# A change to a kernel

A Trainium2 kernel in raw Bass. Each change is traced through the code before it is run; then its result is given, and at the end why.

## The inputs

From the reference program:

~~~python
kernel_name = 'mk_conv_seq_d2_conv_nchw32_r4_f5168c'
~~~

The reference program's inputs, by name, type and shape:

~~~text
x: float32 [16, 32, 32, 32]
L0_conv_w1: float32 [32, 32, 3, 3]
L0_conv_b1: float32 [32]
L0_conv_w2: float32 [32, 64, 3, 3]
L0_conv_b2: float32 [32]
L0_conv_w3: float32 [32, 96, 3, 3]
L0_conv_b3: float32 [32]
L0_conv_w4: float32 [32, 128, 3, 3]
L0_conv_b4: float32 [32]
L0_conv_w5: float32 [32, 160, 3, 3]
L0_conv_b5: float32 [32]
L0_conv_w6: float32 [32, 160, 3, 3]
L0_conv_b6: float32 [32]
L0_conv_H: float32 [32, 32]
L1_conv_w1: float32 [192, 32, 1, 1]
L1_conv_w2: float32 [192, 1, 3, 3]
L1_conv_w3: float32 [32, 192, 1, 1]
~~~

## The kernel

This version passes the check below. Parts that the changes do not touch are left out, as marked.

~~~python
import numpy as np
import concourse.bass as bass
from concourse import mybir
from contextlib import ExitStack
F32 = mybir.dt.float32
F32R = mybir.dt.float32r
F16 = mybir.dt.float16
BF16 = mybir.dt.bfloat16
ALU = mybir.AluOpType
ACT = mybir.ActivationFunctionType
AX = mybir.AxisListType
B, C, S = 16, 32, 32
PX = S * S
NP = 128
PAIRS = B // 2
BATCH = 4
NB = B // BATCH
# ... lines 18 to 22 left out
MAGIC = 12582912.0
# ... lines 24 to 27 left out
ROWS = 8
RUN = 2 * S
PITCH = RUN + 8
DSZ = ROWS * PITCH
HALO = PITCH
OWN_T, OWN_T2, HALO_M2, HALO_P4 = 0, 32, 64, 96
PH = S // 2
# ... lines 35 to 44 left out
def by_rows(pixels):
    return pixels.rearrange("p (a l b) -> p a b l", l=S, b=2)
# ... lines 47 to 52 left out
def dense_block(nc, x_res, x_pads, x_mix, w_conv, bias, w_mix, h_cols, h_rows, b6, w_int, ident_in, keep):
    with ExitStack() as ctx:
        def sb(name, shape, dt=F32):
            return ctx.enter_context(nc.sbuf_tensor(name, shape, dt))
        def sem(name):
            return ctx.enter_context(nc.semaphore(name))
        NM = 6
        ALONE = (2, 5)
        w_raw = sb("w_raw", [NP, NM, 3 * NP])
        w_hl = sb("w_hl", [NP, 2, NM, 3, NP], F32R)
        mix_hl = sb("mix_hl", [NP, 2, MIX], F32R)
        mix4_hl = sb("mix4_hl", [96, MIX], F32R)
        hc = sb("hc", [NP, 3, S])
        hr = sb("hr", [96, S])
        bias_sb = sb("bias_sb", [NP, 4])
        b6_sb = sb("b6_sb", [NP, 1])
        ident, ones = keep.ident, keep.ones
        w2_sum = sb("w2_sum", [NP, NG])
        stat, top, top_d, inv = sb("stat", [NP, 3]), sb("top", [3, 1]), sb("top_d", [3, 3]), sb("inv", [NP, 3])
# ... lines 72 to 77 stand in the diff
        Y = sb("Y", [NP, 2, 8, MIX])
        mix_raw = Y[:, 0, 0:2]
        Zt = sb("Zt", [96, 2, PX])
        St = sb("St", [NP, 2, PX // 4])
        xb = [sb(f"xb{p}", [NP, 2, PX // 4]) for p in range(2)]
        sums_ps = ctx.enter_context(nc.psum_tensor("sums_ps", [NP, 4, HALF], F32))
        mix_ps = ctx.enter_context(nc.psum_tensor("mix_ps", [NP, 4, HALF], F32))
        w_in = [sem(f"w_in{n}") for n in range(NM)]
        mix_in, h_in, c_in = sem("mix_in"), sem("h_in"), sem("c_in")
        w_hi, w_ready = sem("w_hi"), sem("w_ready")
        zeroed, fields_zeroed, ones_set = sem("zeroed"), sem("fields_zeroed"), sem("ones_set")
        w_quantised = sem("w_quantised")
        x_in = [[sem(f"x_in{p}{u}") for u in range(2)] for p in range(2)]
# ... lines 91 to 102 stand in the diff
        y_done, y_out = sem("y_done"), sem("y_out")
        s1_begun, s1_done, zt_done = sem("s1_begun"), sem("s1_done"), sem("zt_done")
        s3_done, st_done, sum_done = sem("s3_done"), sem("st_done"), sem("sum_done")
        xb_in = [sem(f"xb_in{p}") for p in range(2)]
        mx_done = sem("mx_done")
        int_in, id_in, stat_ready, stat_turned = sem("int_in"), sem("id_in"), sem("stat_ready"), sem("stat_turned")
        top_ready, spread, chain = sem("top_ready"), sem("spread"), sem("chain")
        scales_ready = sem("scales_ready")
        def steps(eng, step):
            step(0, 0, -1)
            step(1, 1, 0)
            step(2, 0, 0)
            with eng.Fori(0, 2) as k:
                step(k * 2 + 3, 1, k + 1)
# ... lines 117 to 122 stand in the diff
            return conv_sums(s, u)[64:NP, (f - 1) // 2, :]
        def side_sums(s, u, f):
            if f == 4:
                return conv_sums(s, u)[:, 0, :]
            return sums_ps[:, 2 * u + 1, :] if is_first(s) else mix_ps[:, u, :]
        def banks(p, u):
            return sums_ps if not u and is_before_last(p) else mix_ps
        def is_first(s):
            return isinstance(s, int) and s == 0
        def has_finish(s):
            return not (isinstance(s, int) and s < 2)
        def is_second(s):
            return isinstance(s, int) and s == 1
        def is_last(s):
            return isinstance(s, int) and s == PAIRS
        def is_before_last(s):
            return isinstance(s, int) and s == PAIRS - 1
        def mixed(p, u):
            at = 0 if is_before_last(p) else PX // 4 * u
            return banks(p, u)[0:96, :, at:at + PX // 4] if is_before_last(p) else mix_ps[0:96, :, at:at + PX // 4]
        def no_next(s):
            return isinstance(s, int) and s >= PAIRS - 1
        block = ctx.enter_context(nc.Block())
        @block.sync
        def _(sp):
            def load_x(s, p):
                for u in range(2):
                    sp.dma_start(x_own[p][u][:].rearrange("c a n -> c (a n)"),
                                 x_pads[s * 2 + u]).then_inc(x_in[p][u], 16)
            def halos(s, f, u):
                sp.wait_ge(own_ready[u], s * 3 + f)
# ... lines 154 to 170 stand in the diff
            sp.dma_start(bias_sb[:], bias).then_inc(c_in, 16)
            for n in range(1, NM):
                sp.dma_start(w_raw[:, n, :], w_conv[:, n, :]).then_inc(w_in[n], 16)
            sp.dma_start(hc[:].rearrange("p d l -> p (d l)"), h_cols).then_inc(h_in, 16)
            sp.dma_start(hr[:], h_rows).then_inc(h_in, 16)
            sp.dma_start(mix_raw.rearrange("p k m -> p (k m)"), w_mix).then_inc(mix_in, 16)
            sp.dma_start(b6_sb[:], b6).then_inc(c_in, 16)
            sp.dma_start(ident[:], ident_in).then_inc(id_in, 16)
            def step(s, odd, batch):
                p = s - 1
                if is_last(s):
                    return
                if not no_next(s):
                    if not is_first(s):
                        for u in range(2):
                            sp.wait_ge(x_split[u], s)
                    load_x(s + 1, 1 - odd)
# ... lines 188 to 191 left out
                if is_first(s):
                    sp.wait_ge(w_ready, NM)
                    sp.dma_start(w_raw[:].rearrange("p n m -> p (n m)")[:, 0:W2], w_int).then_inc(int_in, 16)
# ... lines 195 to 202 left out
                sp.wait_ge(mx_done, p + GRANT)
                sp.dma_start(xb[odd][:].rearrange("p u n -> p (u n)"), x_res[s]).then_inc(xb_in[odd], 16)
            steps(sp, step)
        @block.gpsimd
        def _(pool):
            nc.gpsimd.memset(keep.magic[:], IN_BF16)
            nc.gpsimd.memset(keep.fields[:], 0.0).then_inc(fields_zeroed, 1)
            nc.gpsimd.memset(keep.minus_zero[:], -ZERO)
            nc.gpsimd.memset(keep.zero_pt[:], ZERO)
            nc.gpsimd.memset(keep.c2_most[:], 0.0)
            pool.wait_ge(w_quantised, 1)
            w_q = keep.w_q
            for g in range(NG):
                values = w_q[:, W3:WX].rearrange("p (g t) -> p g t", t=16)[:, g, :]
                nc.gpsimd.tensor_tensor(
                    out=keep.diag[:, g], in0=keep.blocks[:].unsqueeze(1).broadcast_to([NP, 16, C]),
                    in1=values.unsqueeze(2).broadcast_to([NP, 16, C]), op=ALU.mult)
            w3 = w_q[:, W1:W3].rearrange("p (g m) -> p g m", m=NP)
            for half in (0, 64):
                nc.gpsimd.tensor_copy(keep.w3_swap[:, :, half:half + 64], w3[:, :, 64 - half:NP - half])
# ... lines 223 to 254 stand in the diff
            def high_4(s, u):
                act.wait_ge(added[u], s * 2 + 2)
                if not is_first(s):
# ... lines 258 to 269 stand in the diff
                n = p * 2 + u
                act.wait_ge(s1_done, p + GRANT)
                for g in groups:
                    act.wait_ge(y_done, n * 8 + g + 1)
                    nc.scalar.activation(Y[:, u, g], banks(p, u)[:, g % 4, 0:MIX], ACT.Copy).then_inc(y_out, 1)
            def high_x(s, odd, turn, us=(0, 1)):
                for u in us:
                    act.wait_ge(x_in[odd][u], turn * 16)
                    if not is_first(s):
                        act.wait_ge(x_used[u], s)
                    nc.scalar.activation(D[0][u][:, 0],
                                         x_own[odd][u][:], ACT.Copy)\
                        .then_inc(x_hi[u], 1)
            def high_w(n):
                act.wait_ge(w_in[n], 16)
                nc.scalar.activation(w_hl[:, 0, n].rearrange("p d m -> p (d m)"), w_raw[:, n, :],
                                     ACT.Copy).then_inc(w_hi, 1)
            def high_mix():
                act.wait_ge(mix_in, 16)
                nc.scalar.activation(mix_hl[:, 0], mix_raw[:, 0], ACT.Copy).then_inc(w_hi, 1)
                nc.scalar.activation(mix4_hl[:], mix_raw[0:96, 1], ACT.Copy).then_inc(w_hi, 1)
            high_x(0, 0, 1, (0,))
            high_w(0)
            high_x(0, 0, 1, (1,))
            high_w(1)
            high_w(2)
            act.wait_ge(c_in, 16)
            def step(s, odd, batch):
                p = s - 1
                if is_last(s):
                    take_mix(p, 0, range(4))
                    copy_4(1)
                    take_mix(p, 0, range(4, 8))
# ... lines 303 to 329 stand in the diff
                if not is_before_last(s):
                    copy_4(1)
            steps(act, step)
            act.wait_ge(sum_done, 2 * PAIRS - 2)
            for q in range(4):
                nc.scalar.activation(fields_phase(keep, NB - 1, 0, q), values_phase(keep, NB - 1, 0, q), ACT.Copy)
        @block.vector
# ... lines 337 to 360 stand in the diff
                add_second(s, f, u)
            def low_x(s, odd, u):
                dve.wait_ge(x_hi[u], s + 1)
                nc.vector.tensor_tensor(
                    out=D[0][u][:, 1], in0=x_own[odd][u][:],
                    in1=D[0][u][:, 0].bitcast(F32), op=ALU.subtract).then_inc(x_split[u], 1)
            def low_f(s, u):
                dve.wait_ge(f_hi[u], s + 1)
                nc.vector.scalar_tensor_tensor(out=F_hl[u][:, 1], in0=F[u][:], scalar=0.0,
                                               in1=F_hl[u][:, 0].bitcast(F32), op0=ALU.max,
                                               op1=ALU.subtract).then_inc(f_lo[u], 1)
            def low_4(s, u):
                dve.wait_ge(x4_hi[u], s + 1)
# ... lines 374 to 380 stand in the diff
                n = p * 2 + u
                dve.wait_ge(s1_done, p + (1 + GRANT + (u if is_before_last(p) else 0)))
                dve.wait_ge(s3_done, n + (GRANT - 1))
                nc.vector.transpose(
                    Zt[:, u, :].rearrange("p (o l) -> p o l", l=S),
                    mixed(p, u).rearrange("p j (g o) -> p o g j", o=C)).then_inc(zt_done, 1)
            def turn_back(p, u):
                dve.wait_ge(s3_done, p * 2 + u + (1 + GRANT))
                nc.vector.transpose(
                    St[:, u].rearrange("p (l i) -> p l i", i=C),
                    banks(p, u)[:, 2 + u, 0:PX // 4].rearrange("p (o l) -> p l o", o=C)).then_inc(st_done, 1)
            def add_up(p, u, odd, batch):
                m, pair = 2 * (1 - odd) + u, 1 - odd
                if u == 0:
                    dve.wait_ge(c_in, 32)
                    dve.wait_ge(xb_in[pair], (batch + 1) * 16)
# ... lines 397 to 399 left out
                for pi in range(2):
                    for a in range(2):
                        k = slice(64 * a, 64 * a + 64)
                        last = nc.vector.scalar_tensor_tensor(
                            out=keep.values[64 * pi:64 * pi + 64, batch, m, PH // 2 * a:PH // 2 * (a + 1), :],
                            in0=st[k, pi], scalar=b6_sb[k], in1=xt[k, pi], op0=ALU.add, op1=ALU.add)
                last.then_inc(sum_done, 1)
# ... lines 407 to 419 left out
            done = [0]
            def link(ins):
                done[0] += 1
                ins.then_inc(chain, 1)
                dve.wait_ge(chain, done[0])
# ... lines 425 to 442 left out
            def quantise_weights():
                w = w_raw[:].rearrange("p n m -> p (n m)")
                for n, (a, b) in enumerate(((0, W1), (W3, W2), (W1, W3))):
                    last = nc.vector.tensor_scalar(w[:, a:b], w[:, a:b], inv[:, n:n + 1], MAGIC,
                                                   ALU.mult, ALU.add)
                link(last)
                link(nc.vector.tensor_scalar(keep.w_q[:], w[:, 0:W2], MAGIC, None, ALU.subtract))
                w_q = keep.w_q
                link(nc.vector.tensor_reduce(w2_sum[:], w_q[:, WX:W2].rearrange("p (g t) -> p g t", t=9),
                                             AX.X, ALU.add))
                nc.vector.tensor_scalar(keep.w2_bias[:], w2_sum[:], -ZERO, None, ALU.mult)
                with nc.allow_low_precision("sums of at most 42, exact in bfloat16"):
                    nc.vector.tensor_reduce(keep.w3_sum[:], w_q[:, W1:W3].rearrange("p (g m) -> p m g", m=NP),
                                            AX.X, ALU.add)
                for q in range(4):
                    last = nc.vector.tensor_copy(keep.blocks[32 * q:32 * q + 32],
                                                 ident[32 * q:32 * q + 32, 32 * q:32 * q + 32])
                last.then_inc(w_quantised, 1)
            def clear_pads(f):
                for u in range(2):
                    d = D[f][u][:].bitcast(F32)
                    flat = d.rearrange("p h a n -> p h (a n)")
                    nc.vector.memset(d[0:64, :, :, 0:4], 0.0)
                    nc.vector.memset(d[0:64, :, :, PITCH - 4:PITCH], 0.0)
                    nc.vector.memset(flat[HALO_M2:HALO_M2 + 32, :, 0:HALO], 0.0)
# ... lines 468 to 477 stand in the diff
            nc.vector.memset(ones[:], 1.0).then_inc(ones_set, 1)
            clear_pads(1)
            low_w(0)
            low_x(0, 0, 0)
            low_x(0, 0, 1)
            low_w(1)
            low_w(2)
            clear_pads(2)
            clear_pads(3)
            dve.wait_ge(zeroed, 6)
            def low_mix():
                dve.wait_ge(w_hi, NM + 2)
                nc.vector.tensor_tensor(out=mix_hl[:, 1], in0=mix_raw[:, 0], in1=mix_hl[:, 0].bitcast(F32),
                                        op=ALU.subtract).then_inc(w_ready, 1)
                nc.vector.tensor_tensor(out=mix4_hl[64:96], in0=mix_raw[64:96, 1],
                                        in1=mix4_hl[64:96].bitcast(F32), op=ALU.subtract).then_inc(w_ready, 1)
            def step(s, odd, batch):
                p = s - 1
                before = 1 - odd, batch - odd
                if is_last(s):
                    turn_s1(p - 1, 1)
                    turn_back(p - 1, 0)
                    turn_back(p - 1, 1)
                    add_up(p - 1, 0, *before)
                    add_up(p - 1, 1, *before)
                    turn_s1(p, 0)
                    largest(p - 1, *before)
                    turn_back(p, 0)
                    add_up(p, 0, odd, batch)
                    largest_last(0)
                    turn_s1(p, 1)
                    turn_back(p, 1)
                    add_up(p, 1, odd, batch)
                    largest_last(1)
# ... lines 512 to 518 stand in the diff
                    for n in range(3, NM):
                        low_w(n)
# ... lines 521 to 529 stand in the diff
                if not no_next(s):
                    low_x(s + 1, 1 - odd, 0)
                    low_x(s + 1, 1 - odd, 1)
                if has_finish(s):
                    add_up(p - 1, 0, *before)
                if is_first(s):
                    weight_peaks()
                split(s, 3, 0)
                split(s, 3, 1)
                if is_first(s):
                    top_weights()
                if is_second(s):
                    quantise_weights()
                    dve.wait_ge(fields_zeroed, 1)
                if has_finish(s):
                    add_up(p - 1, 1, *before)
                    largest(p - 1, *before)
                    into_fields(*before)
                low_f(s, 0)
                low_f(s, 1)
                if is_first(s):
                    weight_scales()
# ... lines 552 to 558 stand in the diff
        @block.tensor
        def _(pe):
            pe.sem_inc(s3_done, GRANT)
            pe.sem_inc(s1_done, GRANT)
            def conv(s, u, f, n, bank, start):
                for d in range(3):
                    for h, (wp, xp) in enumerate(((0, 0), (0, 1), (1, 0))):
                        last = nc.tensor.matmul(conv_sums(s, u)[:, bank, :], w_hl[:, wp, n, d, :],
                                                D[f][u][:, xp, :, 4 * d:4 * d + RUN],
                                                start=start and d == 0 and h == 0,
                                                stop=d == 2 and h == 2, skip_group_check=True)
                return last
            def weights(s, n):
                if is_first(s):
                    pe.wait_ge(w_ready, n)
            def turn_peaks():
                pe.wait_ge(id_in, 16)
                pe.wait_ge(stat_ready, 1)
                pe.wait_ge(added[0], 1)
                nc.tensor.transpose(sums_ps[0:3, 1, 0:NP], stat[:], ident[:]).then_inc(stat_turned, 1)
            def spread_weights():
                pe.wait_ge(top_ready, 1)
                pe.wait_ge(added[1], 1)
                nc.tensor.matmul(sums_ps[:, 3, HALF - 3:HALF], ones[0:3, :], top_d[:], start=True, stop=True)\
                    .then_inc(spread, 1)
            def transform_ready():
                pe.wait_ge(h_in, 32)
                pe.wait_ge(w_ready, NM + 2)
            def conv0(s, u):
                pe.wait_ge(x_split[u], s + 1)
                if not is_first(s) and not is_second(s):
                    pe.wait_ge(added[u], s * 2)
                weights(s, 1)
                conv(s, u, 0, 0, 0, True).then_inc(conv0_done[u], 1)
            def conv0_on(s, u):
                weights(s, 2)
# ... lines 595 to 608 stand in the diff
                if not is_first(s):
                    pe.wait_ge(y_out, (s - 1) * 16 + (5 + u))
                conv_alone(s, u, 2, 2)
            def conv1(s, u):
                weights(s, 4)
                conv(s, u, 1, 3, 1, False)
            def conv2(s, u):
                pe.wait_ge(halo_in[2][u], (s + 1) * 32)
                weights(s, 5)
                conv(s, u, 2, 4, 1, False).then_inc(conv_done[u], 1)
            def conv3(s, u):
                pe.wait_ge(halo_in[3][u], (s + 1) * 32)
                conv_alone(s, u, 4, 5)
            def mix_ready(p, u):
                pe.wait_ge(f_lo[u], p + 1)
                if banks(p, u) is not sums_ps:
                    for done in (zt_done, st_done) if u else (zt_done,):
                        pe.wait_ge(done, p * 2 + GRANT)
            def mix_x4_ready(p, u):
                pe.wait_ge(x4_lo[u], p + 1)
                pe.wait_ge(x4_copied[u], p + 1)
            def mix_rows(p, u, g):
                h, k = g // 4, slice(NP * (g % 4), NP * (g % 4) + NP)
                if g >= 4:
                    pe.wait_ge(y_out, (p * 2 + u) * 8 + (g - 3))
                elif banks(p, u) is sums_ps and g % 2 == 0:
                    pe.wait_ge(added[g // 2], 2 * PAIRS)
                y = banks(p, u)[:, g % 4, 0:MIX]
                for n, (wp, xp) in enumerate(((0, 0), (0, 1), (1, 0))):
                    nc.tensor.matmul(y, F_hl[u][:, xp, h, k], mix_hl[:, wp],
                                     start=n == 0, stop=False, skip_group_check=True)
            def mix_x4(p, u, g):
                nc.tensor.matmul(banks(p, u)[:, g % 4, 0:MIX], X4[u][:, g // 4, NP * (g % 4):NP * (g % 4) + NP],
                                 mix4_hl[:], start=False, stop=True, skip_group_check=True).then_inc(y_done, 1)
# ... lines 643 to 648 left out
            def stage1(p, *us):
# ... lines 650 to 652 left out
                for d in range(3):
                    for j in range(4):
                        k = slice(32 * j, 32 * j + 32)
                        for dy in range(3):
                            at = 96 * d + 32 * dy
                            y = Y[k, us[0]:us[-1] + 1, :, at:at + 32].rearrange("k u g o -> k (u g) o")
                            last = nc.tensor.matmul(out[32 * dy:32 * dy + 32, j, 0:PX // 4 * len(us)], hc[k, d], y,
                                                    start=d == 0, stop=d == 2, skip_group_check=True)
                last.then_inc(s1_done, 1)
            def stage3(p, u):
                pe.wait_ge(zt_done, p * 2 + (u + 1 + GRANT))
                zt = Zt[:, u, :].rearrange("p (o q l) -> p q o l", q=4, o=C)
                for q in range(4):
                    last = nc.tensor.matmul(banks(p, u)[32 * q:32 * q + 32, 2 + u, 0:PX // 4], hr[:], zt[:, q],
                                            start=True, stop=True, skip_group_check=True)
                last.then_inc(s3_done, 1)
            def step(s, odd, batch):
                p = s - 1
                dct = not is_first(s)
# ... lines 672 to 698 left out
                if is_first(s):
# ... lines 700 to 705 left out
                else:
                    if is_second(s):
# ... lines 708 to 711 left out
                        for u in range(2):
                            pe.wait_ge(added[u], 2)
# ... lines 714 to 729 left out
                if is_first(s):
# ... lines 731 to 744 left out
def quantised_block(nc, out, keep):
# ... lines 746 to 748 left out
    with ExitStack() as ctx:
        def sb(name, shape, dt=F32):
            return ctx.enter_context(nc.sbuf_tensor("q_" + name, shape, dt))
        def sem(name):
            return ctx.enter_context(nc.semaphore("q_" + name))
# ... lines 754 to 760 left out
        I = sb("I", [NP, NG, NB, SLOT], F16)
# ... lines 762 to 768 left out
        ps = ctx.enter_context(nc.psum_tensor("ps", [NP, 8, HALF], F32))
# ... lines 770 to 787 left out
        def _(sp):
            for b in range(NB):
                for h in range(2):
                    sp.wait_ge(c3_out, 2 * b + h + 1)
                    at = slice(HALF * h, HALF * h + HALF)
                    sp.dma_start(out[b, :, at], res[:, b % 2, at]).then_inc(stored[b % 2][h], 16)
            for n in range(2):
                for h in range(2):
                    sp.wait_ge(stored[n][h], 16 * NB // 2)
        @block.scalar
        def _(act):
            act.sem_inc(c1_out, GRANT)
            act.sem_inc(c2_out, GRANT)
            for q in range(4):
                last = nc.scalar.activation(fields_phase(keep, NB - 1, 2, q), values_phase(keep, NB - 1, 2, q),
                                            ACT.Copy)
            last.then_inc(fields_ready, 1)
            act.wait_ge(fields_ready, 1)
            act.wait_ge(scale_ready, 1)
            nc.scalar.activation(xq[:, NB - 1, :], fields[:, NB - 1], ACT.Identity,
                                 bias=keep.magic[:], scale=sc[:, 0, 3:4]).then_inc(xq_act, 1)
            act.wait_ge(w1_bias_ready, 1)
            with act.Fori(0, NG // 2) as k:
                for j in C1_ACT:
                    act.wait_ge(c1_done, k * C1_TILES + (j + 1))
                    if j in C1_OFFSET:
                        nc.scalar.activation(c1_tile(by_two, k, j), c1_slot(ps, j), ACT.Relu).then_inc(c1_out, 1)
                    else:
                        nc.scalar.activation(c1_tile(by_two, k, j), c1_slot(ps, j), ACT.Relu,
                                             bias=w1_bias[:, bass.ts(k * 2 + c1_group(j), 1)]).then_inc(c1_out, 1)
            act.wait_ge(scale_ready, 2)
            with act.Fori(0, NG) as g:
                for b in range(NB):
                    act.wait_ge(c2_done, g * NB + (b + 1))
                    nc.scalar.activation(I[:, g, b, 0:PX], ps[:, 2 * b:2 * b + 2].rearrange("p k n -> p (k n)"),
                                         ACT.Relu, bias=keep.w2_bias[:, bass.ts(g, 1)]).then_inc(c2_out, 1)
            act.wait_ge(scale_ready, 3)
            for b in range(NB):
                mine = slice(5 if b == 0 else 4, NG)
                nc.scalar.activation(Iq[:, mine, b, 0:PX], I[:, mine, b, 0:PX], ACT.Identity, bias=zero_pt[:],
                                     scale=sc[:, 2, 3:4]).then_inc(q3_act, 1)
        @block.vector
        def _(dve):
# ... lines 831 to 833 left out
            done = [0]
            def link(ins):
                done[0] += 1
                ins.then_inc(chain, 1)
                dve.wait_ge(chain, done[0])
# ... lines 839 to 931 left out
            def add_result(b):
                for h in range(2):
# ... lines 934 to 936 left out
                    at = slice(HALF * h, HALF * h + HALF)
# ... lines 938 to 941 left out
            for b in range(NB):
                mine = slice(0, 5 if b == 0 else 4)
# ... lines 944 to 949 left out
        def _(pe):
# ... lines 951 to 958 left out
            def keep_busy(count, bank=5):
                for _ in range(count):
                    nc.tensor.matmul(ps[:, bank], w_q[:, 0:NP], w_q[:, 0:HALF], start=True, stop=True)
            def sum_w1():
                for g in range(NG):
                    last = nc.tensor.matmul(ps[:, 5, g:g + 1], w_q[:, NP * g:NP * g + NP], minus_zero[:, 0:1],
                                            start=True, stop=True)
                last.then_inc(w1_summed, 1)
            spread_stat(0, between=sum_w1)
            pe.wait_ge(w1_bias_ready, 1)
            with pe.Fori(0, NG // 2) as k:
                for j in range(C1_TILES):
# ... lines 971 to 978 left out
                    for h in range(2):
# ... lines 980 to 983 left out
                        last = nc.tensor.matmul(c1_slot(ps, j)[:, h], w_q[:, bass.ts(k * 2 + par, NP)],
                                                x_low[:, at:at + CUT],
                                                start=j not in C1_OFFSET, stop=True)
                    last.then_inc(c1_done, 1)
# ... lines 988 to 1001 left out
            def c2_pair(g, two):
# ... lines 1003 to 1006 left out
                for n, quarter in enumerate(zip(*(c2_tile(row, col) for row in range(2) for col in range(2)))):
                    if n in C2_TURNS:
                        pe.wait_ge(c2_half, sets * 8 + C2_TURNS[n])
                    for row, col, b, h, pi, u, v, first, final in quarter:
                        rows = slice(64 * row, 64 * row + 64)
# ... lines 1012 to 1014 left out
                        last = nc.tensor.matmul(
# ... lines 1016 to 1018 left out
                            stop=final and row != b, skip_group_check=True)
                        if final and row == b:
                            last.then_inc(c2_half, 1)
                last.then_inc(c2_done, 2)
# ... lines 1023 to 1025 left out
            def zero_points(*banks):
                for bank in banks:
                    nc.tensor.matmul(ps[:, bank], keep.w3_sum[:], minus_zero[:], start=True, stop=False,
                                     skip_group_check=True)
# ... lines 1030 to 1044 left out
            for b in range(NB):
                pe.wait_ge(q3_ready, b + 1)
                pe.wait_ge(q3_act, b + 1)
                for h in range(2):
                    bank = ps[:, 2 * b + h]
                    for g in range(NG):
                        w3 = w3_swap[:, g] if b % 2 else w_q[:, W1 + NP * g:W1 + NP * g + NP]
                        last = nc.tensor.matmul(bank, w3,
                                                Iq[:, g, b, HALF * h:HALF * h + HALF], start=False,
                                                stop=g == NG - 1, skip_group_check=True)
                    last.then_inc(c3_done, 1)
# ... lines 1056 to 1076 left out
def program(nc, x_res, x_pads, x_mix, w_conv, bias, w_mix, h_cols, h_rows, b6, w_int, ident, out):
    keep = Kept()
    with ExitStack() as ctx:
        def sb(name, shape, dt=F32):
            return ctx.enter_context(nc.sbuf_tensor(name, shape, dt))
        keep.fields = sb("fields", [NP, NB, SLOT])
        keep.values = sb("values", [NP, NB, BATCH, PH, PH])
        keep.mx = sb("mx", [NP, PAIRS + 1])
        keep.ident, keep.ones = sb("ident", [NP, NP]), sb("ones", [NP, NP])
        keep.magic = sb("magic", [NP, 1])
        keep.blocks = sb("blocks", [NP, C], BF16)
        keep.minus_zero, keep.zero_pt = sb("minus_zero", [NP, HALF], BF16), sb("zero_pt", [NP, 1])
        keep.c2_most = sb("c2_most", [NP, 2, PX], F16)
        keep.w3_swap = sb("w3_swap", [NP, NG, NP], BF16)
        keep.diag = sb("diag", [NP, NG, 16, C], BF16)
        keep.w2_bias = sb("w2_bias", [NP, NG])
        keep.w3_sum = sb("w3_sum", [NP, NP], BF16)
        keep.w_scale = sb("w_scale", [NP, 3])
        keep.w_q = sb("w_q", [NP, W2], BF16)
        dense_block(nc, x_res, x_pads, x_mix, w_conv, bias, w_mix, h_cols, h_rows, b6, w_int, ident, keep)
# ... lines 1097 to 1103 stand in the diff
            if conv:
                w = f[f"L0_conv_w{conv}"][:, C * feature:C * feature + C]
                for q, u in enumerate((0, 1, -1, 2)):
                    for j in range(2):
                        if 0 <= u - j + 1 <= 2:
                            w_conv[q, :, n, :, h, j, :] = w[:, :, u - j + 1, :].transpose(1, 2, 0)
    x_pads = np.zeros((B, 4, C, ROWS, 2, S + 4), np.float32)
    for q, u in enumerate((0, 2, -2, 4)):
        for a, b in np.ndindex(8, 2):
            if 0 <= 4 * a + b + u < S:
                x_pads[:, q, :, a, b, 2:2 + S] = f["x"][:, :, 4 * a + b + u]
    x_pads = x_pads.transpose(0, 1, 2, 3, 5, 4)
    bias = np.stack([np.tile(f[f"L0_conv_b{n}"], 4) for n in range(1, 5)], 1)
    w6 = f["L0_conv_w6"].transpose(1, 3, 2, 0).reshape(5, C, MIX)
    w_mix = np.zeros((NP, 2, MIX), np.float32)
    w_mix[:, 0] = w6[0:4].reshape(NP, MIX)
    w_mix[0:96, 1] = np.tile(w6[4], (3, 1))
    x_mix = f["x"].reshape(B, C, 8, 2, 2, S).transpose(0, 1, 3, 2, 4, 5)
    H = f["L0_conv_H"]
    order = np.arange(S).reshape(2, PH // 2, 2).transpose(0, 2, 1).reshape(S)
    h_cols = np.zeros((4, S, 3, S), np.float32)
    h_rows = np.zeros((3, S, S), np.float32)
    for d in range(3):
        lo, hi = max(0, 1 - d), min(S, S + 1 - d)
        h_rows[d, :, lo:hi] = H.T[:, lo + d - 1:hi + d - 1]
    h_cols[:] = h_rows.transpose(1, 0, 2)[:, :, order]
    j = np.arange(S).reshape(8, 2, 2).transpose(1, 0, 2).reshape(S)
    h_rows = h_rows[:, j].reshape(3, S, PH, 2).transpose(0, 1, 3, 2)
# ... lines 1132 to 1147 left out
    return {
        "x_res": x_res.reshape(PAIRS, NP, 2 * PX // 4), "x_pads": x_pads.reshape(B, NP, DSZ), "w_conv": w_conv.reshape(NP, 6, 3 * NP), "bias": bias,
        "x_mix": x_mix.reshape(B, C, PX), "w_mix": w_mix.reshape(NP, 2 * MIX), "h_cols": h_cols.reshape(NP, 3 * S), "h_rows": h_rows.reshape(96, S),
# ... lines 1151 to 1153 left out
def kernel(**inputs):
# ... lines 1155 to 1165 left out
    return np.ascontiguousarray(got.transpose(0, 4, 3, 6, 1, 5, 2)).reshape(B, C, S, S)
~~~

## The check

Each version is built for the chip and then run in the instruction-level simulator with its race detector on. The run must end, and the outputs must be finite and agree with the reference within bounds. A version can fail by a data race, a semaphore race, a deadlock, NaN or inf, wrong values, a read of memory that it has not written, or a refusal by the build. The simulator fills memory that was never written with NaN and refuses most reads of bytes that still belong to an earlier tile.

## Change 1, to the kernel above

~~~diff
--- before.py
+++ after.py
@@ -72,6 +72,7 @@
         x_own = [[sb(f"x_own{p}{u}", [NP, ROWS, PITCH]) for u in range(2)] for p in range(2)]
         D = [[sb(f"D{f}{u}", [NP, 2, ROWS, PITCH], F32R) for u in range(2)] for f in range(4)]
         r = [sb(f"r{u}", [64, 8, 2, S]) for u in range(2)]
+        part = [sb(f"part{u}", [64, 8, 2, S]) for u in range(2)]
         F = [sb(f"F{u}", [NP, 2, HALF]) for u in range(2)]
         F_hl = [sb(f"F_hl{u}", [NP, 2, 2, HALF], F32R) for u in range(2)]
         X4 = [sb(f"X4{u}", [96, 2, HALF], F32R) for u in range(2)]
@@ -91,12 +92,13 @@
         x_hi = [sem(f"x_hi{u}") for u in range(2)]
         x_split = [sem(f"x_split{u}") for u in range(2)]
         x_used = [sem(f"x_used{u}") for u in range(2)]
-        f0_in, f_in, f_hi, f_lo, x4_hi, x4_lo, x4_copied = [[sem(f"{n}{u}") for u in range(2)] for n in (
-            "f0_in", "f_in", "f_hi", "f_lo", "x4_hi", "x4_lo", "x4_copied")]
+        f0_in, f_in, f2_in, f_hi, f_lo, x4_hi, x4_lo, x4_copied = [[sem(f"{n}{u}") for u in range(2)] for n in (
+            "f0_in", "f_in", "f2_in", "f_hi", "f_lo", "x4_hi", "x4_lo", "x4_copied")]
         halo_in = {f: [sem(f"halo_in{f}{u}") for u in range(2)] for f in range(1, 4)}
         conv0_done, conv_done = [[sem(f"{n}{u}") for u in range(2)] for n in ("conv0_done", "conv_done")]
         relu_done = [sem(f"relu_done{u}") for u in range(2)]
         hi_done = sem("hi_done")
+        high2_done = [sem(f"high2_done{u}") for u in range(2)]
         part_out, part_added, added = [[sem(f"{n}{u}") for u in range(2)]
                                        for n in ("part_out", "part_added", "added")]
         own_ready = [sem(f"own_ready{u}") for u in range(2)]
@@ -117,6 +119,8 @@
                 step(k * 2 + 4, 0, k + 1)
             step(7, 1, 3)
             step(8, 0, 3)
+        def own(f, u, h):
+            return D[f][u][0:64, h, :, 4:4 + RUN].rearrange("p a (l b) -> p a b l", b=2)
         def conv_sums(s, u):
             return (mix_ps if is_first(s) else sums_ps)[:, 2 * u:2 * u + 2]
         def own_sum(s, u, f):
@@ -154,17 +158,22 @@
                 flat = D[f][u][:].bitcast(F32).rearrange("p h a n -> p h (a n)")
                 sp.dma_start(flat[HALO_M2:HALO_M2 + 32, :, HALO:DSZ],
                              flat[OWN_T2:OWN_T2 + 32, :, 0:DSZ - HALO]).then_inc(halo_in[f][u], 16)
-                sp.dma_start(flat[HALO_P4:HALO_P4 + 32, :, 0:DSZ - HALO],
-                             flat[OWN_T:OWN_T + 32, :, HALO:DSZ]).then_inc(halo_in[f][u], 16)
+                if (f, u) != (2, 0):
+                    sp.dma_start(flat[HALO_P4:HALO_P4 + 32, :, 0:DSZ - HALO],
+                                 flat[OWN_T:OWN_T + 32, :, HALO:DSZ]).then_inc(halo_in[f][u], 16)
             def gather_x(s, u):
                 if not is_first(s):
                     sp.wait_ge(f_lo[u], s)
                 sp.dma_start(F[u][0:32].rearrange("p h n -> p (h n)"), x_mix[s * 2 + u]).then_inc(f0_in[u], 16)
             def gather(s, f, u):
-                sp.wait_ge(relu_done[u], s * 3 + f)
+                if f == 2:
+                    sp.wait_ge(added[u], s * 2 + 1)
+                else:
+                    sp.wait_ge(relu_done[u], s * 2 + (f + 1) // 2)
+                done, landed = (part[u], f2_in[u]) if f == 2 else (r[u], f_in[u])
                 for h in range(2):
                     sp.dma_start(F[u][32 * f:32 * f + 32, h],
-                                 r[u][32 * h:32 * h + 32].rearrange("p a b l -> p (a b l)")).then_inc(f_in[u], 16)
+                                 done[32 * h:32 * h + 32].rearrange("p a b l -> p (a b l)")).then_inc(landed, 16)
             sp.dma_start(x_own[0][0][:].rearrange("c a n -> c (a n)"), x_pads[0]).then_inc(x_in[0][0], 16)
             sp.dma_start(w_raw[:, 0, :], w_conv[:, 0, :]).then_inc(w_in[0], 16)
             sp.dma_start(x_own[0][1][:].rearrange("c a n -> c (a n)"), x_pads[1]).then_inc(x_in[0][1], 16)
@@ -223,32 +232,41 @@
         @block.scalar
         def _(act):
             def relu(s, f, u):
-                bank = (f - 1) // 2
-                if f == 2:
-                    act.wait_ge(added[u], s * 2 + 1)
-                    nc.scalar.activation(r[u][:], r[u][:], ACT.Relu).then_inc(relu_done[u], 1)
-                    return
                 if f == 1:
                     act.wait_ge(conv0_done[u], s + 1)
+                    if not is_first(s):
+                        act.wait_ge(own_ready[u], s * 3)
+                        act.wait_ge(f_in[u], s * 64)
                 else:
-                    act.wait_ge(conv_done[u], s * 5 + 3)
-                if f == 3:
-                    act.wait_ge(own_ready[u], s * 3 + 2)
-                    act.wait_ge(f_in[u], s * 96 + 64)
-                elif not is_first(s):
-                    act.wait_ge(x4_lo[u], s)
-                    act.wait_ge(x4_copied[u], s)
-                nc.scalar.activation(r[u][:], by_rows(conv_sums(s, u)[0:64, bank, :]),
+                    act.wait_ge(conv_done[u], s * 3 + 2)
+                    act.wait_ge(own_ready[u], s * 3 + 1)
+                    act.wait_ge(f_in[u], s * 64 + 32)
+                nc.scalar.activation(r[u][:], by_rows(conv_sums(s, u)[0:64, (f - 1) // 2, :]),
                                      ACT.Relu, bias=bias_sb[0:64, f - 1:f]).then_inc(relu_done[u], 1)
             def take_part(s, f, u):
-                act.wait_ge(conv_done[u], s * 5 + (1 if f == 2 else 4))
-                act.wait_ge(own_ready[u], s * 3 + f - 1)
-                act.wait_ge(f_in[u], s * 96 + 32 * (f - 1))
-                nc.scalar.activation(r[u][:], by_rows(own_sum(s, u, f)),
+                if f == 2:
+                    act.wait_ge(conv0_done[u], s + 1)
+                    if not is_first(s):
+                        act.wait_ge(x4_lo[u], s)
+                        act.wait_ge(x4_copied[u], s)
+                else:
+                    act.wait_ge(conv_done[u], s * 3 + 2)
+                    act.wait_ge(own_ready[u], s * 3 + 2)
+                    act.wait_ge(f2_in[u], s * 32 + 32)
+                nc.scalar.activation(part[u][:], by_rows(own_sum(s, u, f)),
                                      ACT.Identity, bias=bias_sb[64:NP, f - 1:f]).then_inc(part_out[u], 1)
+            def high_2(s, u):
+                act.wait_ge(added[u], s * 2 + 1)
+                nc.scalar.activation(own(2, u, 0), part[u][:], ACT.Relu).then_inc(high2_done[u], 1)
+            def halo_2(s):
+                act.wait_ge(own_ready[0], s * 3 + 2)
+                flat = D[2][0][:].bitcast(F32).rearrange("p h a n -> p h (a n)")
+                act.dma_start(flat[HALO_P4:HALO_P4 + 32, :, 0:DSZ - HALO],
+                              flat[OWN_T:OWN_T + 32, :, HALO:DSZ]).then_inc(halo_in[2][0], 16)
             def high_f(s, u):
                 act.wait_ge(f0_in[u], s * 16 + 16)
-                act.wait_ge(f_in[u], s * 96 + 96)
+                act.wait_ge(f_in[u], s * 64 + 64)
+                act.wait_ge(f2_in[u], s * 32 + 32)
                 if not is_first(s):
                     act.wait_ge(y_done, (s - 1) * 16 + 8 * (u + 1))
                 nc.scalar.activation(F_hl[u][:, 0], F[u][:], ACT.Relu).then_inc(f_hi[u], 1)
@@ -258,12 +276,12 @@
                     act.wait_ge(y_done, (s - 1) * 16 + 8 * (u + 1))
                 for h in range(2):
                     k = slice(32 * h, 32 * h + 32)
-                    last = nc.scalar.activation(X4[u][k, h], r[u][k].rearrange("p a b l -> p (a b l)"), ACT.Relu)
+                    last = nc.scalar.activation(X4[u][k, h], part[u][k].rearrange("p a b l -> p (a b l)"), ACT.Relu)
                 last.then_inc(x4_hi[u], 1)
             def copy_4(u):
                 for h in range(2):
                     k = slice(32 * h, 32 * h + 32)
-                    last = nc.scalar.activation(X4[u][64:96, h], r[u][k].rearrange("p a b l -> p (a b l)"),
+                    last = nc.scalar.activation(X4[u][64:96, h], part[u][k].rearrange("p a b l -> p (a b l)"),
                                                 ACT.Relu)
                 last.then_inc(x4_copied[u], 1)
             def take_mix(p, u, groups=range(8)):
@@ -303,27 +321,28 @@
                     take_mix(p, 1)
                     return
                 relu(s, 1, 0)
+                take_part(s, 2, 0)
                 relu(s, 1, 1)
+                take_part(s, 2, 1)
                 if is_first(s):
                     for n in range(3, NM):
                         high_w(n)
                     high_mix()
                 else:
                     take_mix(p, 0)
-                take_part(s, 2, 0)
-                take_part(s, 2, 1)
-                relu(s, 2, 0)
-                relu(s, 2, 1)
+                high_2(s, 0)
+                halo_2(s)
+                high_2(s, 1)
                 if not no_next(s):
                     high_x(s + 1, 1 - odd, batch + 2)
                 relu(s, 3, 0)
+                take_part(s, 4, 0)
                 relu(s, 3, 1)
                 if not is_first(s):
                     take_mix(p, 1)
+                take_part(s, 4, 1)
                 high_f(s, 0)
                 high_f(s, 1)
-                take_part(s, 4, 0)
-                take_part(s, 4, 1)
                 high_4(s, 0)
                 copy_4(0)
                 high_4(s, 1)
@@ -337,24 +356,29 @@
         def _(dve):
             for free in (zt_done, st_done, mx_done):
                 dve.sem_inc(free, GRANT)
-            def own(f, u, h):
-                return D[f][u][0:64, h, :, 4:4 + RUN].rearrange("p a (l b) -> p a b l", b=2)
             def split(s, f, u):
                 src = r[u][:]
-                dve.wait_ge(relu_done[u], s * 3 + f)
+                dve.wait_ge(relu_done[u], s * 2 + (f + 1) // 2)
                 high = own(f, u, 0)
                 nc.vector.tensor_copy(high, src).then_inc(hi_done, 1)
-                dve.wait_ge(hi_done, s * 6 + 2 * (f - 1) + u + 1)
+                dve.wait_ge(hi_done, s * 4 + f + u)
                 nc.vector.tensor_tensor(out=own(f, u, 1), in0=src, in1=high.bitcast(F32),
                                         op=ALU.subtract).then_inc(own_ready[u], 1)
+            def split_2(s, u):
+                dve.wait_ge(high2_done[u], s + 1)
+                for b in range(2):
+                    last = nc.vector.scalar_tensor_tensor(
+                        out=own(2, u, 1)[:, :, b, :], in0=part[u][:, :, b, :], scalar=0.0,
+                        in1=own(2, u, 0)[:, :, b, :].bitcast(F32), op0=ALU.max, op1=ALU.subtract)
+                last.then_inc(own_ready[u], 1)
             def add_first(s, f, u):
                 dve.wait_ge(part_out[u], s * 2 + f // 2)
-                dve.wait_ge(conv_done[u], s * 5 + (2 if f == 2 else 5))
-                nc.vector.tensor_tensor(out=r[u][:], in0=by_rows(side_sums(s, u, f))[64:NP], in1=r[u][:],
+                dve.wait_ge(conv_done[u], s * 3 + (1 if f == 2 else 3))
+                nc.vector.tensor_tensor(out=part[u][:], in0=by_rows(side_sums(s, u, f))[64:NP], in1=part[u][:],
                                         op=ALU.add).then_inc(part_added[u], 1)
             def add_second(s, f, u):
                 dve.wait_ge(part_added[u], s * 2 + f // 2)
-                nc.vector.tensor_tensor(out=r[u][:], in0=by_rows(side_sums(s, u, f))[0:64], in1=r[u][:],
+                nc.vector.tensor_tensor(out=part[u][:], in0=by_rows(side_sums(s, u, f))[0:64], in1=part[u][:],
                                         op=ALU.add).then_inc(added[u], 1)
             def add_parts(s, f, u):
                 add_first(s, f, u)
@@ -374,7 +398,7 @@
                 for h in range(2):
                     k, low = slice(32 * h, 32 * h + 32), slice(32 - 32 * h, 64 - 32 * h)
                     last = nc.vector.scalar_tensor_tensor(
-                        out=X4[u][low, h], in0=r[u][k].rearrange("p a b l -> p (a b l)"), scalar=0.0,
+                        out=X4[u][low, h], in0=part[u][k].rearrange("p a b l -> p (a b l)"), scalar=0.0,
                         in1=X4[u][k, h].bitcast(F32), op0=ALU.max, op1=ALU.subtract)
                 last.then_inc(x4_lo[u], 1)
             def turn_s1(p, u):
@@ -468,10 +492,10 @@
                     nc.vector.memset(flat[HALO_P4:HALO_P4 + 32, :, DSZ - HALO:DSZ], 0.0).then_inc(zeroed, 1)
             def low_w(n):
                 dve.wait_ge(w_hi, n + 1)
-                cols = slice(0, 64 if n in ALONE else NP)
+                cols = slice(64 if n in ALONE else 0, NP)
                 if n in ALONE:
                     nc.vector.tensor_copy(w_hl[:, 1, n, :, 64:NP], w_hl[:, 0, n, :, 64:NP].bitcast(F32))
-                nc.vector.tensor_tensor(out=w_hl[:, 1, n, :, cols],
+                nc.vector.tensor_tensor(out=w_hl[:, 1, n, :, 0:64 if n in ALONE else NP],
                                         in0=w_raw[:, n, :].rearrange("p (d m) -> p d m", d=3)[:, :, cols],
                                         in1=w_hl[:, 0, n, :, cols].bitcast(F32),
                                         op=ALU.subtract).then_inc(w_ready, 1)
@@ -512,7 +536,6 @@
                     return
                 split(s, 1, 0)
                 if has_finish(s):
-                    turn_s1(p - 1, 0)
                     turn_s1(p - 1, 1)
                 split(s, 1, 1)
                 if is_first(s):
@@ -521,9 +544,9 @@
                     low_mix()
                 add_parts(s, 2, 0)
                 add_first(s, 2, 1)
-                split(s, 2, 0)
+                split_2(s, 0)
                 add_second(s, 2, 1)
-                split(s, 2, 1)
+                split_2(s, 1)
                 if has_finish(s):
                     turn_back(p - 1, 0)
                     turn_back(p - 1, 1)
@@ -552,7 +575,7 @@
                 add_parts(s, 4, 0)
                 add_parts(s, 4, 1)
                 low_4(s, 0)
-                if is_before_last(s):
+                if not is_first(s):
                     turn_s1(p, 0)
                 low_4(s, 1)
             steps(dve, step)
@@ -595,14 +618,11 @@
                 conv(s, u, 0, 1, 1, True).then_inc(x_used[u], 1)
             def conv_alone(s, u, f, n):
                 weights(s, n + 1)
-                bank, side = conv_sums(s, u)[:, (f - 1) // 2, :], side_sums(s, u, f)
                 for d in range(3):
-                    last = nc.tensor.matmul(bank, w_hl[:, 0, n, d, :], D[f - 1][u][:, 1, :, 4 * d:4 * d + RUN],
-                                            start=False, stop=d == 2, skip_group_check=True)
-                last.then_inc(conv_done[u], 1)
-                for d in range(3):
-                    last = nc.tensor.matmul(side, w_hl[:, 1, n, d, :], D[f - 1][u][:, 0, :, 4 * d:4 * d + RUN],
-                                            start=d == 0, stop=d == 2, skip_group_check=True)
+                    for w, x in ((0, 1), (1, 0)):
+                        last = nc.tensor.matmul(side_sums(s, u, f), w_hl[:, w, n, d, :],
+                                                D[f - 1][u][:, x, :, 4 * d:4 * d + RUN],
+                                                start=d == 0 and w == 0, stop=d == 2 and w == 1, skip_group_check=True)
                 last.then_inc(conv_done[u], 1)
             def conv1_alone(s, u):
                 pe.wait_ge(halo_in[1][u], (s + 1) * 32)
@@ -1097,7 +1117,7 @@
         quantised_block(nc, out, keep)
 def lay_out(a):
     f = {n: np.asarray(v) for n, v in a.items()}
-    groups = ((0, (1, 2)), (0, (3, 4)), (1, (2, 2)), (1, (3, 4)), (2, (3, 4)), (3, (4, 4)))
+    groups = ((0, (1, 2)), (0, (3, 4)), (1, (0, 2)), (1, (3, 4)), (2, (3, 4)), (3, (0, 4)))
     w_conv = np.zeros((4, C, len(groups), 3, 2, 2, C), np.float32)
     for n, (feature, convs) in enumerate(groups):
         for h, conv in enumerate(convs):
~~~

### Trace

1. Hunks in order.
 - New SBUF `part[u]`, [64, 8, 2, S] fp32: 2 KiB per partition each, 4 KiB in all.
 - New semaphores `f2_in[u]` and `high2_done[u]`. `own` moves to the outer scope.
 - `halos` skips the P4 copy for (2, 0); `halo_2` issues it from the scalar queue.
 - `gather` f=2 reads `part`, waits `added`, and increments `f2_in`.
 - `relu` keeps f=1 and f=3. `take_part`, `high_4`, `copy_4`, `add_*` and `low_4` move from `r` to `part`. `high_2` writes D[2] high and `split_2` writes its low.
 - Counts change: `conv_done` 5 to 3 per step, `relu_done` 3 to 2, `hi_done` 6 to 4, `f_in` 96 to 64.
 - `low_w` columns for ALONE, the `turn_s1` placement, `conv_alone`, and the `groups` weights change.

2. Weights for ALONE n=2, 5. Before, groups (2,2) put conv 2 in both column halves. Now the first half is conv 0, which `if conv:` leaves out, so w_raw columns 0:64 are presumably zero and 64:128 hold W. High `w_hl[:,0]` is [0 | Wh]. In `low_w`, `tensor_copy` puts Wh into low columns 64:128, and the subtract writes columns 0:64 from raw[64:128] − high[64:128] = Wl. So w_hl[:,1] = [Wl | Wh]. Shapes: out 64 wide, inputs `slice(64, NP)` 64 wide. For other n, both are 0:128. The weights agree.

3. `conv_alone` products into the side bank: w=0 with x=1 gives [0 | Wh·xl]; w=1 with x=0 gives [Wl·xh | Wh·xh]. Their sum is [Wl·xh | Wh·xl + Wh·xh]. `add_first` adds partitions 64:128, `add_second` adds 0:64: all three products. `start` falls on d=0, w=0 only. It clears the side bank; its 128 output columns cover all quadrants. The accumulation is right.

4. Does the own part still arrive? f=2: own_sum is conv_sums[64:128, bank 0], where conv0 with group (1,2) places conv 2's share of feature 0. Previously bank 0 also received Wh·xl from conv_alone, which had to finish before `take_part`; now it does not. So waiting on `conv0_done` suffices for f=2. For f=4, bank 1 holds convs 3 and 4 from n=1, 3, 4; conv2 ends it with `conv_done`.

5. `conv_done` per step: conv1_alone 1, conv2 1, conv3 1, total 3. Printed uses: add_first f=2 s*3+1, relu 3 and take_part 4 s*3+2, add_first f=4 s*3+3. These agree. Which side bank holds f=4? `side_sums(…4)` is conv_sums bank 0. conv3 starts bank 0 anew, clearing it; the readers of bank 0 are relu 1 and take_part 2. conv3 waits `halo_in[2]`-type events after these: halo_in[3] follows own_ready 3, which follows relu 3 on the scalar queue; relu 3 came after high_2, which waited `added`, which waited `part_out`. Both readers are complete.

6. Bank sharing: relu(1) and take_part(2) both read bank 0 from the scalar engine, in one queue. Does PE write bank 0 meanwhile? After conv0, conv0_on writes bank 1 and conv1_alone writes the side bank: sums_ps bank 2u+1 in the first step, mix_ps bank u later. For s≥1 conv_sums uses sums_ps 2u, 2u+1, so the side bank for f=2 is mix_ps[u], shared with stage 1 and mix outputs.

7. So stage 1 output in mix_ps and its reader `turn_s1` need tracing. `mixed(p,u)` reads mix_ps[0:96, all four banks]. Before, `turn_s1(p-1, 0)` ran early in the next step; now it runs at the end of step s as `turn_s1(p, 0)` for every s≥1. In step s with p=s-1 it handles pair s-1; in step s+1 the removed line would have handled p-1 = s-1. The same pairs are covered: s=1 gives pair 0, s=6 pair 5, s=7 (before-last) pair 6. The last step's `turn_s1(p-1,1)` and `turn_s1(p,0)` are unchanged. No pair is skipped or doubled.

8. `turn_s1(p,0)` waits `s1_done` ≥ p+1+GRANT and `s3_done` ≥ 2p+GRANT-1. At s=1: s1_done must be 1 from stage1(0), which needs Y from take_mix(0,1), which the scalar does in step 1 after relu(3,1). Could PE place stage1(p) after something that needs DVE work behind turn_s1? DVE at that point has finished add_parts 4 and low_4(0); only low_4(1) follows, and then the next step's split. PE's order lines 672 to 729 are left out. The mixes that need x4_lo of pair s run in step s+1, which also needs take_mix. stage1(p) needs only y_out of pair p, so it precedes the next step's mixes of pair s if the Y buffer is shared. s3_done ≥ 2p+GRANT-1 needs stage3(p-1,0), one count: stage3(p-1,0) needs turn_s1(p-1,0), earlier on DVE. stage3(p-1,1) needs turn_s1(p-1,1), done at this step's start. No cycle on the printed lines.

9. Could DVE block low_4(1) while PE or ACT needs it first? ACT's end of step is high_4(1), copy_4(1), which need `added` from DVE, all before turn_s1. ACT's next-step take_part(2,1) needs x4_lo[1], after turn_s1(p,0), which needs stage1(p) and stage3(p-1,0). ACT's take_mix(p,1) was issued before that, at relu(3,1), so y_out completes. This holds.

10. `part[u]` lifetime. take_part 2 writes; add_first and add_second update; high_2, split_2 and the gather read; take_part 4 overwrites, waiting own_ready s*3+2 (split_2) and f2_in s*32+32 (both gather DMAs); high_2 is earlier on ACT, and own_ready implies high2_done. Then high_4, copy_4 and low_4 read; the next take_part 2 waits x4_lo and x4_copied at s. All readers are covered. own_ready order per u is split 1, split_2, split 3: 3s+1, +2, +3.

11. `r[u]` lifetime. relu 1 writes; split 1 and gather 1 read; relu 3 waits own_ready 3s+1 and f_in 64s+32; next relu 1 waits own_ready 3s and f_in 64s. f_in gains 32 per gather, two per step. relu_done: f=1 → 2s+1, f=3 → 2s+2. hi_done: f+u gives 1, 2, 3, 4 per step, matching the DVE order split 1 (0,1), split 3 (0,1).

12. D[2] overwrite. high_2 now writes D[2] high from ACT. Previous readers are PE conv2 matmuls of step s-1 (D[2] feeds conv2), DVE's split_2 and halo DMAs. high_2(s) waits `added` 2s+1, after conv_done 3s+1, which PE issues after step s-1's conv2; matmuls complete in order. The halo copies of s-1 were awaited by conv2 through halo_in. Initially `clear_pads(2)` writes only columns 0:4 and the ends of rows, plus halo rows; high_2 writes columns 4:68 of partitions 0:64, disjoint, and at step 0 DVE completes them before the adds in order.

13. `halo_2` is on ACT: waits own_ready[0] ≥ 3s+2, i.e. split_2 complete, and high2_done is implied through it. Its destination is partitions 96:128, read by conv2 via halo_in[2][0] = 32(s+1): 16 from SP plus 16 from ACT per step. Two queues increment it, but PE needs the whole 32, and step s+1's increments cannot come before conv2(s). Deadlock check: ACT waits split_2(0); DVE does it after add_first(2,1), needing part_out[1] (already issued) and conv_done[1]; PE's conv1_alone for u=1 is needed. For s≥1 ACT's take_mix(p,0) sits before high_2, as it formerly sat before take_part 2.

14. At step 0, does ACT's earlier take_part 2 create a PSUM clash? It reads mix_ps bank 2u after conv0_done, while PE writes bank 2u+1. turn_peaks and spread_weights use sums_ps. Separate banks.

15. dtype: high_2 writes an F32R tile, as the earlier tensor_copy did. split_2 reads `part` (partitions 0:64) and own (0:64): same start quadrant. The 3-D slices [:, :, b, :] match. `add_first` has a PSUM input at partition 64 and an SBUF input at 0, one PSUM input only, as legal. `gather` f=2 reads pre-ReLU sums, but high_f applies Relu and low_f max 0, so F is right.

16. Space: 4 KiB per partition is added; the full total cannot be formed since several tensors are left out. Semaphores grow by four.

17. Does SP's gather order stall? gather f=2 waits added 2s+1, earlier than the old relu_done. The SP calls are unseen, but every event becomes available no later than before. `low_f` still waits f_hi, and high_f waits f0_in, f_in 64(s+1), f2_in 32(s+1). take_part(4,1) now follows take_mix(p,1) and precedes high_f; it needs f2_in and conv_done 3s+2 only.

18. take_part(4,0) sits between relu(3,0) and relu(3,1): conv_done[0] ≥ 3s+2 was already met by relu 3, f2_in by SP's gather. If SP issues gather(3,0) before gather(2,1), relu(3,1) does not need f2_in[1], so no loop appears. PE reading mix banks during take_part 4's sums_ps reads: conv3 writes bank 0, take_part reads bank 1.

19. Weighing: the riskiest new access is ACT's write of D[2] high and its late halo copy, closed by `added` ≥ 2s+1 and the full 32 on `halo_in[2][0]`. The moved `turn_s1` rests partly on unprinted PE order, with no cycle seen. The forecast is a pass.

Verdict before the run: it passes the check (chance of passing: 75 in 100).

### Result

The version passed the check. It also gave the right result on a Trainium2 chip.

## Why change 1 passed

A near version failed with a semaphore race:

~~~text
SemaphoreRace: SP (I-105) increments semaphore 128:f_in1 from 64 to 80 and is not ordered after Activation (I-494)'s wait for it >= 64, which can be met by SP (I-93) (incremented it to 48), SP (I-94) (incremented it to 64) and also by SP (I-94) (incremented it to 64) and this update: on hardware the wait may pass after either.
~~~

From that version to this one:

~~~diff
--- before.py
+++ after.py
@@ -93,6 +93,6 @@
         x_split = [sem(f"x_split{u}") for u in range(2)]
         x_used = [sem(f"x_used{u}") for u in range(2)]
-        f0_in, f_in, f_hi, f_lo, x4_hi, x4_lo, x4_copied = [[sem(f"{n}{u}") for u in range(2)] for n in (
-            "f0_in", "f_in", "f_hi", "f_lo", "x4_hi", "x4_lo", "x4_copied")]
+        f0_in, f_in, f2_in, f_hi, f_lo, x4_hi, x4_lo, x4_copied = [[sem(f"{n}{u}") for u in range(2)] for n in (
+            "f0_in", "f_in", "f2_in", "f_hi", "f_lo", "x4_hi", "x4_lo", "x4_copied")]
         halo_in = {f: [sem(f"halo_in{f}{u}") for u in range(2)] for f in range(1, 4)}
         conv0_done, conv_done = [[sem(f"{n}{u}") for u in range(2)] for n in ("conv0_done", "conv_done")]
@@ -171,8 +171,8 @@
                 else:
                     sp.wait_ge(relu_done[u], s * 2 + (f + 1) // 2)
-                done = part[u] if f == 2 else r[u]
+                done, landed = (part[u], f2_in[u]) if f == 2 else (r[u], f_in[u])
                 for h in range(2):
                     sp.dma_start(F[u][32 * f:32 * f + 32, h],
-                                 done[32 * h:32 * h + 32].rearrange("p a b l -> p (a b l)")).then_inc(f_in[u], 16)
+                                 done[32 * h:32 * h + 32].rearrange("p a b l -> p (a b l)")).then_inc(landed, 16)
             sp.dma_start(x_own[0][0][:].rearrange("c a n -> c (a n)"), x_pads[0]).then_inc(x_in[0][0], 16)
             sp.dma_start(w_raw[:, 0, :], w_conv[:, 0, :]).then_inc(w_in[0], 16)
@@ -237,9 +237,9 @@
                     if not is_first(s):
                         act.wait_ge(own_ready[u], s * 3)
-                        act.wait_ge(f_in[u], s * 96)
+                        act.wait_ge(f_in[u], s * 64)
                 else:
                     act.wait_ge(conv_done[u], s * 3 + 2)
                     act.wait_ge(own_ready[u], s * 3 + 1)
-                    act.wait_ge(f_in[u], s * 96 + 32)
+                    act.wait_ge(f_in[u], s * 64 + 32)
                 nc.scalar.activation(r[u][:], by_rows(conv_sums(s, u)[0:64, (f - 1) // 2, :]),
                                      ACT.Relu, bias=bias_sb[0:64, f - 1:f]).then_inc(relu_done[u], 1)
@@ -253,5 +253,5 @@
                     act.wait_ge(conv_done[u], s * 3 + 2)
                     act.wait_ge(own_ready[u], s * 3 + 2)
-                    act.wait_ge(f_in[u], s * 96 + 64)
+                    act.wait_ge(f2_in[u], s * 32 + 32)
                 nc.scalar.activation(part[u][:], by_rows(own_sum(s, u, f)),
                                      ACT.Identity, bias=bias_sb[64:NP, f - 1:f]).then_inc(part_out[u], 1)
@@ -266,5 +266,6 @@
             def high_f(s, u):
                 act.wait_ge(f0_in[u], s * 16 + 16)
-                act.wait_ge(f_in[u], s * 96 + 96)
+                act.wait_ge(f_in[u], s * 64 + 64)
+                act.wait_ge(f2_in[u], s * 32 + 32)
                 if not is_first(s):
                     act.wait_ge(y_done, (s - 1) * 16 + 8 * (u + 1))
~~~

The easiest break was counting three gathers per step on one semaphore after `part[u]` was split from `r[u]`. The near version did that. Its `take_part` waited `act.wait_ge(f_in[u], s * 96 + 64)`, which for `u` = 1 is 64 in the first step; no other printed wait on `f_in` asks for 64, so it is the named Activation wait. `relu(s, 3, 1)` is issued before it and releases `gather` of f=3. SP's increment from 64 to 80 may therefore come before the wait, and no line orders it after the wait or after the increments to 48 and 64 that the wait counts. On hardware the count could then be met by f=3 DMA progress while f=2 still reads `part[u]`, which `take_part` overwrites. The rule is in the message; the Trainium skill's DMA page states the same danger for in-flight DMAs sharing a semaphore.

Here `done, landed = (part[u], f2_in[u])` gives f=2 its own count, and the wait is the full `s * 32 + 32`. The next `f2_in` increment follows `added` of the next step, hence the next `take_part`, later on the scalar queue. On `f_in`, f=3 is released by `relu` itself, after its wait for `s * 64 + 32`; the next f=1 gather follows the next `relu`, after `high_f`'s wait for `s * 64 + 64`.

The kernel before the change had one buffer `r[u]`: relu 3 waited `s * 96 + 64` before releasing gather 3, so increments were serial.

The trace in hindsight. The forecast was right. Step 10 comes nearest to deciding it: `take_part` 4 waits `f2_in` at `s*32+32`, "both gather DMAs". Step 11 recounts `f_in` correctly as 32 per gather, two per step. Neither asks whether a later increment could meet a wait early, which is the near version's fault; that ordering closes, as `relu` 3 and the next `take_part` release the later gathers. At least three steps are inexact on the printed code, without harm to the verdict. Step 17 says that `take_part(4,1)` needs `f2_in` and `conv_done` only, while it also waits for `own_ready[u]` at `s * 3 + 2`, which step 10 names. Step 18 speaks of "PE reading mix banks", though TensorE only writes PSUM. Step 7 says that `mixed` reads `mix_ps`, which does not hold for pair 7 with `u` = 0, where `banks` gives `sums_ps`. Step 17's "every event becomes available no later than before" is unproved, and steps 8, 17 and 18 lean on left-out PE or SP order; the result settles those doubts for this version. The chip run also gave the right result.

To carry over. When a change gives one of several DMA transfers its own source buffer, check for each wait on their shared semaphore whether a later transfer's increment is still released only after that wait, or after the increments that the wait counts; if neither, give that transfer its own count.
